# A change to a kernel

A Trainium2 kernel in raw Bass. Each change is traced through the code before it is run; then its result is given, and at the end why.

## The inputs

From the reference program:

~~~python
kernel_name = 'mk_gnn_preln_d4_gnn_r32_c58b31'
~~~

The reference program's inputs, by name, type and shape:

~~~text
x: float32 [50000, 128]
src: int32 [25000]
dst: int32 [25000]
edge_type_9: int32 [25000]
L0_gnn_W_msg: float32 [128, 128]
L0_gnn_b_msg: float32 [128]
L0_gnn_edge_embed: float32 [9, 128]
L0_gnn_W_ih: float32 [384, 128]
L0_gnn_W_hh: float32 [384, 128]
L0_gnn_b_ih: float32 [384]
L0_gnn_b_hh: float32 [384]
L1_gnn_W: float32 [128, 128]
L1_gnn_virtual_node: float32 [1, 128]
L2_gnn_coeffs_t: float32 [3]
L2_gnn_lin_weight: float32 [3, 128, 128]
L2_gnn_lin_bias: float32 [3, 128]
L2_gnn_att_src: float32 [3, 1, 4, 32]
L2_gnn_att_dst: float32 [3, 1, 4, 32]
L3_gnn_W1_l: float32 [128, 128]
L3_gnn_b1: float32 [128]
L3_gnn_W1_r: float32 [128, 128]
L3_gnn_W2_l: float32 [128, 128]
L3_gnn_b2: float32 [128]
L3_gnn_W2_r: float32 [128, 128]
~~~

## The kernel

This version passes the check below. Parts that the changes do not touch are left out, as marked.

~~~python
import concourse.bass as bass
from concourse import mybir
from concourse.alu_op_type import AluOpType as ALU
from contextlib import ExitStack
F32 = mybir.dt.float32
I32 = mybir.dt.int32
BF16 = mybir.dt.bfloat16
ACT = mybir.ActivationFunctionType
AX_X = mybir.AxisListType.X
P = 128
D = 128
NODES = 50000
EDGES = 25000
TILES = 400
NODES_PAD = P * TILES
REAL_P = NODES // TILES
GROUP = 4
GROUPS = TILES // GROUP
COLS = -(-EDGES // P)
EDGES_PAD = P * COLS
RING = 14
HALF = RING // 2
STEPS = COLS // RING
TYPES = 9
WIDE = 144
SLOTS = WIDE - D
# ... lines 27 to 35 left out
CLEAR = 3200
# ... lines 37 to 41 left out
def due(value):
    return not isinstance(value, int) or value > 0
# ... lines 44 to 50 left out
class Ctx:
    def __init__(self, nc, stack):
        self.nc, self.stack, self.sems = nc, stack, []
    def sb(self, name, shape, dt=F32):
        return self.stack.enter_context(self.nc.sbuf_tensor(name, shape, dt))
    def ps(self, name, shape, dt=F32):
        return self.stack.enter_context(self.nc.psum_tensor(name, shape, dt))
    def sem(self, name):
        s = self.stack.enter_context(self.nc.semaphore(name))
        self.sems.append(s)
        return s
    def phase(self):
        self.stack.push(lambda kind, *_: self.clear() if kind is None else None)
        return self.stack.enter_context(self.nc.Block())
    def clear(self):
# ... lines 66 to 82 left out
def rows_by_group(table, width):
    return table.rearrange("(p j) d -> p (j d)", p=P)
def setup(nc, A, K):
    with ExitStack() as st:
        c = Ctx(nc, st)
        cur = c.sb("cur", [P, COLS]); prv = c.sb("prv", [P, COLS]); nxt = c.sb("nxt", [P, COLS])
        cur_i = c.sb("cur_i", [P, COLS], I32); prv_i = c.sb("prv_i", [P, COLS], I32)
        nxt_i = c.sb("nxt_i", [P, COLS], I32); typ_i = c.sb("typ_i", [P, COLS], I32)
        typ = c.sb("typ", [P, COLS]); is_end = c.sb("is_end", [P, COLS]); tmp = c.sb("tmp", [P, COLS])
# ... lines 92 to 103 left out
        head = c.sb("head_cols", [P, COLS]); one = c.sb("one_cols", [P, COLS]); count = c.sb("edge_count", [P, COLS])
        deg = c.sb("edge_deg", [P, COLS]); spare = c.sb("spare_rows", [P, COLS])
        s_ld = c.sem("setup_loaded"); s_z = c.sem("zero_ready"); s_cm = c.sem("carry_mask_ready")
# ... lines 107 to 109 left out
        loads = [
            (cur_i, A["dst"][1:1 + EDGES_PAD].rearrange("(p c) -> p c", p=P)),
            (prv_i, A["dst"][0:EDGES_PAD].rearrange("(p c) -> p c", p=P)),
            (nxt_i, A["dst"][2:2 + EDGES_PAD].rearrange("(p c) -> p c", p=P)),
            (K["src_idx"], A["src"].rearrange("(p c) -> p c", p=P)),
            (typ_i, A["etype"].rearrange("(p c) -> p c", p=P)),
            (iota, A["iota"]), (tri, A["tri"]), (tri_t, A["tri_t"]), (K["ident"], A["ident"]),
            (lw, A["lin_w"]), (lwt, A["lin_wt"]), (coef, A["coef"].partition_broadcast(P)),
            (cols, A["att_cols"]), (blk, A["blk"]), (bm, A["b_msg"]),
            (emb, A["emb"]), (w_msg, A["w_msg"]), (w_ih, A["w_ih"]), (part, A["part"]), (K["w_hh"], A["w_hh"]),
            (bb, A["b_gru"]), (K["w1"], A["w1"]), (K["vn"], A["vn"]), (K["w1l"], A["w1l"]),
            (K["w1r"], A["w1r"]), (K["w2lr"], A["w2lr"]), (K["b1"], A["b1"]),
            (K["b2_bc"], A["b2"].partition_broadcast(P)), (K["real"], A["real"]), (K["valid"], A["valid"]),
            (spare, A["spare"]),
        ]
        @block.sync
        def _(sp):
            for t, src in loads:
                sp.dma_start(t[:], src).then_inc(s_ld, 16)
            sp.wait_ge(s_z, 1)
            for k in range(TILES * WIDE // CLEAR):
                sp.dma_start(rows_by_group(K["ag_wide"], WIDE)[:, k * CLEAR:(k + 1) * CLEAR],
                             K["zero"][:]).then_inc(K["wide_cleared"], 16)
        @block.vector
        def _(v):
            step = stepper(v, s_v)
            v.memset(K["zero"][:], 0.0).then_inc(s_z, 1)
# ... lines 137 to 142 left out
            step(v.tensor_tensor(K["same"][:], prv[:], cur[:], ALU.is_equal))
# ... lines 144 to 149 left out
            step(v.tensor_scalar(head[:], cur[:], cur[:, 0:1], K["same"][:, 0:1], ALU.is_equal, ALU.mult))
# ... lines 151 to 164 left out
            step(v.tensor_tensor_scan(count[:], K["same"][:], one[:], 0.0, ALU.mult, ALU.add))
# ... lines 166 to 169 left out
            step(v.tensor_tensor(K["onehot"][:], typ[:].unsqueeze(2).to_broadcast([P, COLS, 16]),
                                 iota[:].unsqueeze(1).to_broadcast([P, COLS, 16]), ALU.is_equal))
            step(v.tensor_copy(cur_bc[:, 0, :], cur[:, 0:1].to_broadcast([P, P])))
            step(v.tensor_copy(cur_bc[:, 1, :], cur[:, COLS - 1:COLS].to_broadcast([P, P])))
# ... lines 174 to 186 left out
            step(v.scalar_tensor_tensor(K["carry_qp"][:], pt[:, 0:P], cur[:, COLS - 1:COLS], tri[:],
                                        ALU.is_equal, ALU.mult))
            v.tensor_copy(small[:, 5:6], count[:, COLS - 1:COLS]).then_inc(s_cm, 1)
# ... lines 190 to 205 left out
            v.wait_ge(s_cc, 1)
            step(v.tensor_copy(small[:, 6:7], pk[:, 0:1]))
            step(v.scalar_tensor_tensor(deg[:], head[:], small[:, 6:7], count[:], ALU.mult, ALU.add))
            step(v.reciprocal(K["inv_edge"][:], deg[:]))
            step(v.tensor_tensor(tmp[:], K["inv_edge"][:], K["head_end"][:], ALU.mult))
            step(v.tensor_reduce(K["inv_head"][:], tmp[:], AX_X, ALU.max))
        @block.tensor
        def _(pe):
            pe.wait_ge(s_bc, 1)
            pe.transpose(pt[:, 0:P], cur_bc[:, 0, :], K["ident"][:])
            pe.transpose(pt[:, P:2 * P], cur_bc[:, 1, :], K["ident"][:])
            pe.matmul(pu[:, 0:2 * HEADS], w2[:], ab[:, D:XT_W], start=True, stop=True)
            pe.matmul(pu[:, 2 * HEADS:2 * HEADS + XT_W], bias_bc[:], ab[:],
                      start=True, stop=True).then_inc(s_pe, 1)
            pe.wait_ge(s_em, 1)
            pe.matmul(pw[:, 0:3 * D], w_msg[:], w_ih[:], start=True, stop=True)
# ... lines 222 to 228 stand in the diff
    with ExitStack() as st:
        c = Ctx(nc, st)
        n = lambda s: f"{tag}_{s}"
        gi = c.sb(n("gather_idx"), [P, RING], I32)
        si = c.sb(n("scatter_idx"), [P, RING], I32)
        g = c.sb(n("rows"), [P, RING, D])
        h = c.sb(n("norm_rows"), [P, RING, D]) if norm else g
# ... lines 236 to 241 stand in the diff
        carry = c.ps(n("carry"), [P, width])
        s_start = c.sem(n("fix_cleared")); s_clear = c.sem(n("run_cleared")); clears = 1 + (node_stream == "colsum")
        s_gi = c.sem(n("gather_idx_ready")); s_si = c.sem(n("scatter_idx_ready"))
        s_g = K["gather_sems"]
        s_sc = K["scatter_sems"]
        s_bn = c.sem(n("bn_done")); s_mv = c.sem(n("mean_var_done")); s_sd = c.sem(n("std_done"))
        s_rs = c.sem(n("rstd_done")); s_nm = c.sem(n("shift_done")); s_h = c.sem(n("normed"))
        s_run = c.sem(n("run_done")); s_fx, s_out = K["fix_sems"]; s_ca = c.sem(n("carry_done"))
        s_fd = c.sem(n("fixed_done"))
        stream = node_stream is not None
        if stream:
            PER = 7
# ... lines 254 to 260 stand in the diff
        if node_stream == "colsum":
            nr = c.sb(n("node_rn"), [P, PER, GROUP * 2]); nh = c.sb(n("node_h"), [P, PER, GROUP * D])
            acc = c.sb(n("edge_acc"), [P, D]); row = c.sb(n("sum_row"), [1, GROUP * D])
            prow = c.ps(n("node_sum"), [1, GROUP * D]); pcol = c.ps(n("sum_col"), [P, 8])
            s_nr = c.sem(n("node_rn_done")); s_nh = c.sem(n("node_h_done")); s_np = c.sem(n("node_summed"))
            s_ac = c.sem(n("edge_acc_done")); s_row = c.sem(n("row_done")); s_col = c.sem(n("col_done"))
            s_v = c.sem(n("v_done"))
        block = c.phase()
        last_step = STEPS - 1
        if stream:
            @block.sync
            def _(sp):
                rows = rows_by_group(table, D)
                def load(i, m):
                    q = i * PER + m
                    if due(q - PER + 1):
                        if node_stream == "stats":
                            sp.wait_ge(s_nu, q - PER + 1)
                        else:
                            sp.wait_ge(s_nh, (q - PER + 1) * GROUP)
                    sp.dma_start(nx[:, m, :], rows[:, bass.ds(q * (GROUP * D), GROUP * D)]).then_inc(s_nx[m], 16)
# ... lines 282 to 298 stand in the diff
            idx, head_idx = (K["add_idx"], K["head_add_idx"]) if into else (K["dst_idx"], K["head_idx"])
            pool.memset(fix[:], 0.0).then_inc(s_start, 1)
            pool.wait_ge(s_start, 1)
            def gather_index(i, half):
                a = half * HALF
                pool.tensor_copy(gi[:, a:a + HALF], K["src_idx"][:, bass.ds(i * RING + a, HALF)]).then_inc(s_gi, 1)
            def gather(i, k):
                if norm:
                    used, count = s_h, i * RING + k + 1 - RING
                else:
                    used, count = s_run, i * RING + k + 1 - RING
                idx_count = held(pool, reg, i * 2 + k // HALF + 1)
                pool.wait_ge(s_start, 1)
                pool.wait_ge(s_gi, idx_count)
                if due(count):
                    count = held(pool, reg, count)
                    pool.wait_ge(s_start, 1)
                    pool.wait_ge(used, count)
                pool.indirect_dma_start(g[:, k, :], None, table,
# ... lines 318 to 323 left out
            def body(i):
                last = isinstance(i, int) and i == STEPS - 1
                for k in range(RING):
                    if k % HALF == 0:
                        half = k // HALF
                        if not last:
                            for kk in range(k, k + HALF):
                                pool.wait_ge(s_g[kk], g0 + i * 16 + 16)
                            gather_index(i + 1, half)
                        if due(i):
                            for kk in range(k, k + HALF):
                                pool.wait_ge(s_sc[kk], sc0 + i * 16)
                        pool.wait_ge(s_start, 1)
                        pool.tensor_copy(si[:, k:k + HALF],
                                         idx[:, bass.ds(i * RING + k, HALF)]).then_inc(s_si, 1)
                    if not last:
                        gather(i + 1, k)
                    idx_count = held(pool, reg, i * 2 + k // HALF + 1)
                    pool.wait_ge(s_start, 1)
                    pool.wait_ge(s_si, idx_count)
                    if isinstance(i, int) and i == 0 and k == 0 and onehot:
# ... lines 345 to 350 stand in the diff
                            turn = held(pool, reg, sc0 + (i * 16 + 16 if k >= HALF else i * 16))
                            pool.wait_ge(s_start, 1)
                            pool.wait_ge(s_sc[(k - HALF) % RING], turn)
                    pool.indirect_dma_start(sums, bass.IndirectOffsetOnAxis(si[:, k:k + 1], 0),
                                            res[:, k, :], None, bounds_check=NODES_PAD - 1,
                                            oob_is_err=into, compute_op=ALU.add if into else ALU.bypass).then_inc(s_sc[k], 16)
            looped(pool, body, STEPS, last=True)
            for k in range(RING):
                pool.wait_ge(s_sc[k], sc0 + 16 * STEPS)
            head = bass.IndirectOffsetOnAxis(head_idx[:, 0:1], 0)
            if not into:
                pool.indirect_dma_start(fix[:], None, sums, head, bounds_check=NODES_PAD - 1,
                                        oob_is_err=False).then_inc(s_fx, 16)
            pool.wait_ge(s_fd, 1)
            pool.indirect_dma_start(sums, head, fixed[:], None, bounds_check=NODES_PAD - 1,
                                    oob_is_err=into, compute_op=ALU.add if into else ALU.bypass).then_inc(s_out, 16)
            pool.wait_ge(s_out, at["fix_written"] + 16)
        @block.vector
        def _(v):
            reg = v.alloc_register(n("vector_count"))
            v.memset(run[:], 0.0).then_inc(s_clear, 1)
            if node_stream == "colsum":
# ... lines 373 to 375 left out
            def node_group(i, m):
# ... lines 377 to 388 left out
                v.tensor_copy(K["node_mv"][:, bass.ds(q * (2 * GROUP), 2 * GROUP)], nmv[:, m, :]).then_inc(s_nu, 1)
            def body(i):
                for half in (0, 1):
                    a = half * HALF
                    u = i * 2 + half
                    if norm:
# ... lines 395 to 404 left out
                        v.wait_ge(s_sd, u + 1)
                        v.reciprocal(rs[:, a:a + HALF], sd[:, a:a + HALF]).then_inc(s_rs, 1)
                        v.wait_ge(s_rs, u + 1)
                        v.scalar_tensor_tensor(nm[:, a:a + HALF], mv[:, a:a + HALF, 0], -1.0,
                                               rs[:, a:a + HALF], ALU.mult, ALU.mult).then_inc(s_nm, 1)
                    if node_stream == "stats":
                        for m in (range(0, 4) if half == 0 else range(4, PER)):
                            node_group(i, m)
                    for k in range(a, a + HALF):
                        col = i * RING + k
                        if norm:
                            v.wait_ge(s_h, col + 1)
                        else:
                            v.wait_ge(s_g[k], g0 + i * 16 + 16)
                        if due(col):
                            v.wait_ge(s_run, col)
                        if due(i) and not mean:
# ... lines 422 to 433 stand in the diff
                                v.wait_ge(s_sc[k], sc0 + i * 16)
                            v.tensor_scalar(res[:, k, :], run[:, k, :], K["inv_edge"][:, bass.ds(col, 1)], None,
                                            ALU.mult).then_inc(s_res, 1)
                        if node_stream == "colsum":
                            if due(col):
                                v.wait_ge(s_ac, col)
                            v.scalar_tensor_tensor(acc[:], h[:, k, :], K["valid"][:, bass.ds(col, 1)], acc[:],
                                                   ALU.mult, ALU.add).then_inc(s_ac, 1)
            looped(v, body, STEPS)
            if node_stream == "stats":
                for m in range(REST):
                    node_group(STEPS, m)
            if node_stream == "colsum":
                v.wait_ge(s_np, GROUPS)
                v.tensor_copy(row[:], prow[:]).then_inc(s_row, 1)
                v.wait_ge(s_col, 1)
# ... lines 450 to 452 left out
            if not into:
                v.wait_ge(s_fx, at["fix_rows"] + 16)
            if mean:
# ... lines 456 to 459 left out
        if norm:
            @block.scalar
            def _(act):
                reg = act.alloc_register(n("act_count"))
                def node_group(i, m):
# ... lines 465 to 468 left out
                    act.copy(nr[:, m, :], K["node_rn"][:, bass.ds(q * (2 * GROUP), 2 * GROUP)]).then_inc(s_nr, 1)
# ... lines 470 to 475 left out
                def body(i):
                    for half in (0, 1):
# ... lines 478 to 484 left out
                        if node_stream == "colsum":
# ... lines 486 to 488 left out
                        for k in range(a, a + HALF):
                            if due(i):
                                act.wait_ge(s_run, (i - 1) * RING + k + 1)
                                if node_stream == "colsum":
# ... lines 493 to 495 left out
                looped(act, body, STEPS)
                if node_stream == "colsum":
                    for m in range(REST):
                        node_group(STEPS, m)
        @block.tensor
        def _(pe):
            if node_stream == "colsum":
                def node_group(i, m):
                    q = i * PER + m
                    pe.wait_ge(s_nh, q * GROUP + GROUP)
                    start = isinstance(i, int) and i == 0 and m == 0
                    end = isinstance(i, int) and i == STEPS and m == REST - 1
                    pe.matmul(prow[:], K["real"][:, 0:1], nh[:, m, :], start=start, stop=end,
                              skip_group_check=True).then_inc(s_np, 1)
                def body(i):
                    for m in range(PER):
                        node_group(i, m)
                looped(pe, body, STEPS)
                for m in range(REST):
                    node_group(STEPS, m)
                pe.wait_ge(s_row, 1)
                pe.wait_ge(s_ac, COLS)
                for j in range(GROUP):
                    pe.matmul(pcol[:, 0:1], row[0:1, j * D:(j + 1) * D], K["ones"][0:1, 0:1],
# ... lines 520 to 525 stand in the diff
        c = Ctx(nc, st)
        sd = c.sb(f"{tag}_sd", [P, TILES])
        s_sd = c.sem(f"{tag}_sd_done"); s_v = c.sem(f"{tag}_rstd_done")
        block = c.phase()
        mv = K["node_mv"][:].rearrange("p (j t) -> p j t", t=2)
        rn = K["node_rn"][:].rearrange("p (j t) -> p j t", t=2)
        @block.scalar
        def _(act):
            act.activation(sd[:], mv[:, :, 1], ACT.Sqrt, bias=K["eps"][:, 0:1]).then_inc(s_sd, 1)
        @block.vector
        def _(v):
            v.wait_ge(s_sd, 1)
            v.reciprocal(rn[:, :, 0], sd[:]).then_inc(s_v, 1)
            v.wait_ge(s_v, 1)
            v.scalar_tensor_tensor(rn[:, :, 1], mv[:, :, 0], -1.0, rn[:, :, 0], ALU.mult, ALU.mult)
def gru_nodes(nc, K, x_in, x_out):
    with ExitStack() as st:
        c = Ctx(nc, st)
        x = c.sb("gru_x", [P, GROUP, GROUP * D]); ag = c.sb("gru_sum", [P, GROUP, GROUP, WIDE])
# ... lines 545 to 549 left out
        t = c.sb("gru_t", [P, 2, GROUP * D]); u = c.sb("gru_u", [P, 2, GROUP * D])
        nn = c.sb("gru_n", [P, 2, GROUP * D]); d = c.sb("gru_d", [P, 2, GROUP * D])
        e = c.sb("gru_e", [P, 2, GROUP * D]); hw = c.sb("gru_new", [P, 2, GROUP * D])
        xo = c.sb("gru_xo", [P, GROUP, GROUP * D])
        bs = c.sb("gru_bn", [P, GROUP, GROUP, 6]); mv = c.sb("gru_mv", [P, GROUP, 2 * GROUP])
        pA, pB, pO, pR, pZ, pI, pH = (c.ps(f"gru_p{k}", [P, GROUP * D]) for k in "ABORZIH")
        pC = c.ps("gru_pC", [STACK, GROUP * D], BF16)
        s_x = [c.sem(f"gru_x_in{k}") for k in range(GROUP)]
        s_a = [c.sem(f"gru_sum_in{k}") for k in range(GROUP)]
        s_o = [c.sem(f"gru_out{k}") for k in range(GROUP)]
        s_rn = c.sem("gru_rn_done"); s_hn = c.sem("gru_hn_done"); s_ta = c.sem("gru_h_transposed")
        s_tb = c.sem("gru_sum_transposed"); s_tc = c.sem("gru_counts_transposed")
        s_hT = c.sem("gru_hT_done"); s_aT = c.sem("gru_aT_done"); s_cT = c.sem("gru_cT_done")
        s_hi = c.sem("gru_counts_high"); s_lo = c.sem("gru_counts_low")
        s_gr = c.sem("gru_gate_r"); s_gh = c.sem("gru_gate_h"); s_gi = c.sem("gru_gate_i"); s_gz = c.sem("gru_gate_z")
        s_r = c.sem("gru_r_done"); s_z = c.sem("gru_z_done"); s_t = c.sem("gru_t_done"); s_u = c.sem("gru_u_done")
        s_n = c.sem("gru_n_done"); s_d = c.sem("gru_d_done"); s_e = c.sem("gru_e_done"); s_h = c.sem("gru_new_done")
# ... lines 567 to 574 stand in the diff
            def store(q, k):
                sp.wait_ge(s_xo, q + 1)
                sp.dma_start(xw[:, bass.ds(q * W, W)], xo[:, k, :]).then_inc(s_o[k], 16)
            def body(i):
                for k in range(GROUP):
                    q = i * GROUP + k
                    if due(q - GROUP + 1):
                        sp.wait_ge(s_xo, q - GROUP + 1)
                        sp.wait_ge(s_hn, q - GROUP + 1)
                    sp.dma_start(x[:, k, :], xr[:, bass.ds(q * W, W)]).then_inc(s_x[k], 16)
                    if due(q - GROUP + 1):
                        sp.wait_ge(s_tb, q - GROUP + 1)
# ... lines 587 to 592 stand in the diff
            for q in range(GROUPS - 3, GROUPS):
# ... lines 594 to 599 stand in the diff
            def normalise(i, q, k):
                pool.tensor_copy(rn[:, k, :], K["node_rn"][:, bass.ds(q * (2 * GROUP), 2 * GROUP)]).then_inc(s_rn, 1)
                n1 = held(pool, reg, q + 1)
                pool.wait_ge(s_k, 1)
                pool.wait_ge(s_rn, n1)
                n2 = held(pool, reg, i * 16 + 16)
                pool.wait_ge(s_k, 1)
                pool.wait_ge(s_x[k], n2)
                if due(q - 1):
                    n3 = held(pool, reg, q - 1)
                    pool.wait_ge(s_k, 1)
                    pool.wait_ge(s_ta, n3)
                for j in range(GROUP):
                    ins = pool.tensor_scalar(hn[:, k % 2, j * D:(j + 1) * D], x[:, k, j * D:(j + 1) * D],
                                             rn[:, k, 2 * j:2 * j + 1], rn[:, k, 2 * j + 1:2 * j + 2],
                                             ALU.mult, ALU.add)
                ins.then_inc(s_hn, 1)
            def mix(q, b):
# ... lines 618 to 620 left out
                pool.wait_ge(s_z, q + 1)
# ... lines 622 to 630 left out
            looped(pool, body, GROUPS // GROUP)
            mix(GROUPS - 2, 0)
            mix(GROUPS - 1, 1)
        @block.scalar
        def _(act):
            def gates(q, b):
# ... lines 637 to 645 left out
                act.activation(z[:, b, :], pZ[:], ACT.Sigmoid, bias=K["b_rz"][:, 1:2]).then_inc(s_z, 1)
            def copies(q, b):
                act.wait_ge(s_tb, q + 1)
                if due(q - 1):
                    act.wait_ge(s_gz, q - 1)
                act.activation(aT[:, b, :], pB[:], ACT.Identity).then_inc(s_aT, 1)
                act.wait_ge(s_ta, q + 1)
                if due(q - 1):
                    act.wait_ge(s_d, q - 1)
                act.activation(hT[:, b, :], pA[:], ACT.Relu).then_inc(s_hT, 1)
            def body(i):
                for k in range(GROUP):
                    q = i * GROUP + k
                    copies(q, k % 2)
                    if due(q):
                        gates(q - 1, (k - 1) % 2)
            looped(act, body, GROUPS // GROUP)
            gates(GROUPS - 1, 1)
        @block.vector
# ... lines 665 to 670 stand in the diff
                             for a in (0, STACK // 2))
                v.wait_ge(s_a[k], i * 16 + 16)
                if due(q - 1):
                    v.wait_ge(s_tc, q - 1)
                v.tensor_copy(high, counts).then_inc(s_hi, 1)
                v.wait_ge(s_hi, q + 1)
                v.tensor_tensor(low, counts, high, ALU.subtract).then_inc(s_lo, 1)
            def new(q, b):
                v.wait_ge(s_e, q + 1)
                if due(q - 1):
                    v.wait_ge(s_to, q - 1)
                v.tensor_tensor(hw[:, b, :], e[:, b, :], nn[:, b, :], ALU.add).then_inc(s_h, 1)
            def copy_counts(q, b):
                v.wait_ge(s_tc, q + 1)
                if due(q - 1):
                    v.wait_ge(s_gz, q - 1)
                v.tensor_copy(cT[:, b, :], pC[:]).then_inc(s_cT, 1)
# ... lines 688 to 701 left out
            def stats(q, k):
# ... lines 703 to 713 left out
                v.tensor_copy(K["node_mv"][:, bass.ds(q * (2 * GROUP), 2 * GROUP)], mv[:, k, :]).then_inc(s_st, 1)
            def body(i):
                for k in range(GROUP):
# ... lines 717 to 726 left out
                    if due(q - 1):
                        stats(old, ok)
            looped(v, body, GROUPS // GROUP, peel=2)
            new(GROUPS - 2, 0)
            add(0, GROUPS - 2, GROUP - 2, (GROUPS // GROUP - 1) * 16)
            n_input(GROUPS - 1, 1)
            stats(GROUPS - 2, GROUP - 2)
            new(GROUPS - 1, 1)
            add(0, GROUPS - 1, GROUP - 1, (GROUPS // GROUP - 1) * 16)
            stats(GROUPS - 1, GROUP - 1)
        @block.tensor
        def _(pe):
            ident = K["ident"]
            def turn_sums(i, q, k):
# ... lines 741 to 743 left out
                for j in range(GROUP):
                    ins = pe.transpose(pB[:, j * D:(j + 1) * D], ag[:, k, j, 0:D], ident[:])
# ... lines 746 to 760 left out
            def gates(q, b, more=True):
# ... lines 762 to 764 left out
                for p, g, parts, done, free in ((pR, 0, "hic", s_gr, s_r), (pH, 2, "h", s_gh, s_t),
                                                (pI, 2, "ic", s_gi, s_u), (pZ, 1, "hic", s_gz, s_z)):
# ... lines 767 to 773 left out
                    if p is pR and more:
                        turn_counts(q + 1, 1 - b)
                    if p is pH and due(q):
# ... lines 777 to 793 left out
            looped(pe, body, GROUPS // GROUP)
            gates(GROUPS - 1, 1, more=False)
            back(GROUPS - 1, 1)
def gin_nodes(nc, K, x_in, x_out):
    with ExitStack() as st:
        c = Ctx(nc, st)
        W = GROUP * D
        x = c.sb("gin_x", [P, GROUP, W]); ag = c.sb("gin_sum", [P, GROUP, W])
        rn = c.sb("gin_rn", [P, GROUP, 2 * GROUP]); hn = c.sb("gin_hn", [P, 2, W]); tr = c.sb("gin_t", [P, 2, W])
        tT = c.sb("gin_tT", [P, 2, W]); xo = c.sb("gin_xo", [P, GROUP, W])
        bs = c.sb("gin_bn", [P, 2, GROUP, 6]); mv = c.sb("gin_mv", [P, 2, GROUP, 2])
        sd = c.sb("gin_sd", [P, 2, GROUP]); rs = c.sb("gin_rs", [P, 2, GROUP]); nm = c.sb("gin_nm", [P, 2, GROUP])
        h2 = c.sb("gin_h2", [P, 2, W]); h2T = c.sb("gin_h2T", [P, 2, W])
        xt = c.sb("gin_xt", [P, GROUP, GROUP, XT_W]); ad = c.sb("gin_ad", [P, GROUP, GROUP, HEADS])
        pA = [c.ps(f"gin_pA{b}", [P, W]) for b in range(2)]; pB = [c.ps(f"gin_pB{b}", [P, W]) for b in range(2)]
        pC = [c.ps(f"gin_pC{b}", [P, W]) for b in range(2)]; pD = [c.ps(f"gin_pD{b}", [P, 2, XT_W]) for b in range(2)]
# ... lines 810 to 818 left out
        xr, ar, xw = rows_by_group(x_in, D), rows_by_group(K["ag"], D), rows_by_group(x_out, D)
        xtw, adw = rows_by_group(K["xt"], XT_W), rows_by_group(K["ad"], HEADS)
        N = GROUPS // GROUP
        @block.sync
        def _(sp):
            def body(i):
                for k in range(GROUP):
# ... lines 826 to 828 left out
                    sp.dma_start(x[:, k, :], xr[:, bass.ds(q * W, W)]).then_inc(s_x[k], 16)
                    sp.dma_start(ag[:, k, :], ar[:, bass.ds(q * W, W)]).then_inc(s_a[k], 16)
# ... lines 831 to 836 left out
        def _(pool):
            reg = pool.alloc_register("gin_pool")
            def normalise(i, q, k):
                pool.tensor_copy(rn[:, k, :], K["node_rn"][:, bass.ds(q * (2 * GROUP), 2 * GROUP)]).then_inc(s_rn, 1)
# ... lines 841 to 875 left out
            normalise_new(GROUPS - 2, GROUP - 2)
            normalise_new(GROUPS - 1, GROUP - 1)
        @block.scalar
        def _(act):
# ... lines 880 to 890 left out
            def store_x(q, k):
                act.wait_ge(s_xo, q + 1)
                act.dma_start(xw[:, bass.ds(q * W, W)], xo[:, k, :]).then_inc(s_o[k], 16)
            def store_xt(q, k):
                act.wait_ge(s_ad, q + 1)
                act.dma_start(xtw[:, bass.ds(q * (GROUP * XT_W), GROUP * XT_W)].rearrange("p (j w) -> p j w", w=XT_W),
                             xt[:, k, :, :]).then_inc(s_xs[k], 16)
                act.dma_start(adw[:, bass.ds(q * (GROUP * HEADS), GROUP * HEADS)].rearrange("p (j w) -> p j w", w=HEADS),
# ... lines 899 to 912 left out
            deviation(GROUPS - 1, 1)
            for q in range(GROUPS - 3, GROUPS):
                turned_new(q, q % 2)
            for q in range(GROUPS - 2, GROUPS):
                store_x(q, q % GROUP)
            for q in range(GROUPS - 5, GROUPS):
                store_xt(q, q % GROUP)
        @block.vector
        def _(v):
            reg = v.alloc_register("gin_vector")
            v.memset(sd[:], 1.0).then_inc(s_k, 1)
            def add_sums(i, q, k):
# ... lines 925 to 928 left out
                v.scalar_tensor_tensor(tr[:, k % 2, :], hn[:, k % 2, :], 0.0, ag[:, k, :], ALU.max, ALU.add).then_inc(s_tr, 1)
# ... lines 930 to 936 left out
            def stats(q, k):
# ... lines 938 to 968 left out
            def body(i):
                for k in range(GROUP):
                    q = i * GROUP + k
                    add_sums(i, q, k)
                    if due(q):
                        add(q - 1, (k - 1) % GROUP, (i if k >= 1 else i - 1) * 16)
                        stats(q - 1, (k - 1) % GROUP)
# ... lines 976 to 980 left out
            last = GROUPS - 1
            add(last, GROUP - 1, (N - 1) * 16)
            stats(last, GROUP - 1)
            scale(last, 1)
            for q in range(GROUPS - 4, GROUPS):
                rows(q, q % GROUP, (N - 1) * 16)
        @block.tensor
        def _(pe):
# ... lines 989 to 1029 left out
            for q in range(GROUPS - 3, GROUPS):
                turn_new(q, q % 2)
                transform(q, q % 2)
def gat_gather(nc, K, G):
    at = earlier(K, gathered=16 * STEPS, scattered=16 * STEPS)
    g0, sc0 = at["gathered"], at["scattered"]
    with ExitStack() as st:
# ... lines 1037 to 1044 left out
        def _(pool):
# ... lines 1046 to 1048 left out
            def body(i):
                for k in range(RING):
                    if k % HALF == 0:
# ... lines 1052 to 1056 left out
                        pool.tensor_copy(gi[:, k:k + HALF], K["src_idx"][:, bass.ds(i * RING + k, HALF)]).then_inc(s_gi, 1)
                        pool.tensor_copy(di[:, k:k + HALF], K["dst_row"][:, bass.ds(i * RING + k, HALF)]).then_inc(s_di, 1)
# ... lines 1059 to 1071 left out
            looped(pool, body, STEPS)
        @block.scalar
        def _(act):
            def body(i):
                for k in range(RING):
                    act.wait_ge(s_start, 1)
                    act.wait_ge(s_g[k], g0 + i * 16 + 16)
                    act.copy(G["rows"][:, bass.ds(i * RING + k, 1), :].rearrange("p a w -> p (a w)"),
                             g[:, k, :]).then_inc(s_cp, 1)
            looped(act, body, STEPS)
        @block.vector
        def _(v):
            def body(i):
                for k in range(RING):
                    v.wait_ge(s_g[k], g0 + i * 16 + 16)
                    v.wait_ge(s_a[k], sc0 + i * 16 + 16)
                    v.tensor_tensor(G["alpha"][:, bass.ds(i * RING + k, 1), :].rearrange("p a w -> p (a w)"),
                                    g[:, k, D:D + HEADS], a[:, k, :], ALU.add).then_inc(s_al, 1)
            looped(v, body, STEPS)
def gat_weights(nc, K, G):
    with ExitStack() as st:
        c = Ctx(nc, st)
        pen = c.sb("gat_pen", [P, COLS]); d = c.sb("gat_drop", [P, COLS, HEADS])
# ... lines 1095 to 1098 left out
        def _(v):
            step = stepper(v, s_v)
            step(v.scalar_tensor_tensor(al[:], al[:], 0.2, al[:], ALU.mult, ALU.max))
            step(v.tensor_scalar(pen[:], K["same"][:], -1.0, FAR, ALU.add, ALU.mult))
# ... lines 1103 to 1105 left out
            step(v.tensor_tensor(d[:, 1:COLS, :], top[:, 0:COLS - 1, :], top[:, 1:COLS, :], ALU.subtract))
# ... lines 1107 to 1110 left out
            step(v.tensor_tensor(rescale[:], rescale[:], K["same"][:].unsqueeze(2).to_broadcast([P, COLS, HEADS]), ALU.mult))
            for h in range(HEADS):
                step(v.tensor_tensor_scan(al[:, :, h], rescale[:, :, h], w[:, :, h], 0.0, ALU.mult, ALU.add))
            for o, src in ((G["head_den"], al), (G["head_top"], top)):
                step(v.tensor_tensor(d[:], src[:], K["head_end"][:].unsqueeze(2).to_broadcast([P, COLS, HEADS]), ALU.mult))
                step(v.tensor_reduce(o[:], d[:].rearrange("p c h -> p h c"), AX_X, ALU.add))
            step(v.tensor_copy(G["tail_den"][:], al[:, COLS - 1, :]))
            step(v.tensor_copy(G["tail_top"][:], top[:, COLS - 1, :]))
# ... lines 1119 to 1125 left out
def gat_sum(nc, K, G, x):
    at = earlier(K, scattered=16 * STEPS, fix_written=16)
    sc0 = at["scattered"]
    with ExitStack() as st:
        c = Ctx(nc, st)
        si = c.sb("gsum_idx", [P, RING], I32); run = c.sb("gsum_run", [P, RING, D]); tmp = c.sb("gsum_tmp", [P, 2, D])
# ... lines 1132 to 1139 left out
        s_t = c.sem("gsum_rescaled"); s_run = c.sem("gsum_run_done"); s_res = c.sem("gsum_result_done")
# ... lines 1141 to 1148 left out
        def spread(col):
            return col.unsqueeze(2).to_broadcast([P, HEADS, HD])
        @block.gpsimd
        def _(pool):
            reg = pool.alloc_register("gsum_pool")
            def body(i):
                for k in range(RING):
                    if k % HALF == 0:
# ... lines 1157 to 1160 left out
                        pool.tensor_copy(si[:, k:k + HALF],
                                         K["add_idx_whole"][:, bass.ds(i * RING + k, HALF)]).then_inc(s_si, 1)
# ... lines 1163 to 1174 left out
            looped(pool, body, STEPS)
            for k in range(RING):
                pool.wait_ge(s_sc[k], sc0 + 16 * STEPS)
# ... lines 1178 to 1187 left out
        def _(v):
            v.memset(run[:], 0.0).then_inc(s_clear, 1)
            v.memset(hd[:], 0.0).then_inc(s_clear, 1)
            v.wait_ge(s_clear, 2)
            def body(i):
                if due(i):
                    v.wait_ge(s_run, i * RING)
                rows = G["rows"][:, bass.ds(i * RING, RING), 0:D].rearrange("p c (h e) -> p c h e", h=HEADS)
                w = G["weight"][:, bass.ds(i * RING, RING), :].unsqueeze(3).to_broadcast([P, RING, HEADS, HD])
                v.tensor_tensor(wr[:].rearrange("p c (h e) -> p c h e", h=HEADS), rows, w, ALU.mult).then_inc(s_w, 1)
                v.wait_ge(s_w, i + 1)
                for k in range(RING):
                    col = i * RING + k
                    rescale = G["rescale"][:, bass.ds(col, 1), :].rearrange("p a h -> p (a h)")
                    rden = G["alpha"][:, bass.ds(col, 1), :].rearrange("p a h -> p (a h)")
                    if due(col):
                        v.wait_ge(s_run, col)
                    v.tensor_tensor(heads(tmp[:, k % 2, :]), heads(run[:, (k - 1) % RING, :]), spread(rescale),
                                    ALU.mult).then_inc(s_t, 1)
                    if due(col):
                        v.wait_ge(s_hd, col)
                        v.scalar_tensor_tensor(hd[:], run[:, (k - 1) % RING, :], K["head_end"][:, bass.ds(col - 1, 1)],
                                               hd[:], ALU.mult, ALU.add).then_inc(s_hd, 1)
                    else:
                        v.tensor_copy(hd[:], run[:, RING - 1, :]).then_inc(s_hd, 1)
                    v.wait_ge(s_t, col + 1)
                    v.tensor_tensor(run[:, k, :], tmp[:, k % 2, :], wr[:, k, :], ALU.add).then_inc(s_run, 1)
                    v.wait_ge(s_run, col + 1)
                    if due(i):
                        v.wait_ge(s_sc[k], sc0 + i * 16)
                    v.tensor_tensor(heads(res[:, k, :]), heads(run[:, k, :]), spread(rden), ALU.mult).then_inc(s_res, 1)
            looped(v, body, STEPS)
            step = stepper(v, s_v)
            v.wait_ge(s_hd, COLS)
            step(v.scalar_tensor_tensor(hd[:], run[:, RING - 1, :], K["head_end"][:, COLS - 1:COLS], hd[:],
# ... lines 1223 to 1245 left out
        def _(pe):
# ... lines 1247 to 1255 left out
            for h in range(HEADS):
                pe.matmul(pc[:, h * HD:(h + 1) * HD], ge[:, h, :], run[:, RING - 1, h * HD:(h + 1) * HD],
# ... lines 1258 to 1261 left out
def sage_first(nc, K, x_in, u_out, y_out):
    with ExitStack() as st:
        c = Ctx(nc, st)
        W = GROUP * D
        x = c.sb("s1_x", [P, GROUP, W]); ag = c.sb("s1_sum", [P, GROUP, W]); rn = c.sb("s1_rn", [P, GROUP, 2 * GROUP])
        hn = c.sb("s1_hn", [P, 2, W]); hT = c.sb("s1_hT", [P, 2, W])
        aT = c.sb("s1_aT", [P, 2, W]); hA = c.sb("s1_h1", [P, 2, W]); xb = c.sb("s1_xb", [P, GROUP, W])
        uo = c.sb("s1_u", [P, GROUP, W]); yo = c.sb("s1_y", [P, GROUP, W])
        pA = c.ps("s1_pA", [P, W]); pB = c.ps("s1_pB", [P, W]); pC = c.ps("s1_pC", [P, W])
        pU = [c.ps(f"s1_pU{b}", [P, W]) for b in range(2)]; pY = [c.ps(f"s1_pY{b}", [P, W]) for b in range(2)]
# ... lines 1272 to 1278 left out
        xr, ar = rows_by_group(x_in, D), rows_by_group(K["ag"], D)
        uw, yw = rows_by_group(u_out, D), rows_by_group(y_out, D)
        N = GROUPS // GROUP
        @block.sync
        def _(sp):
            def store(q, k):
                sp.wait_ge(s_u, q + 1)
                sp.dma_start(uw[:, bass.ds(q * W, W)], uo[:, k, :]).then_inc(s_uo[k], 16)
                sp.wait_ge(s_y, q + 1)
                sp.dma_start(yw[:, bass.ds(q * W, W)], yo[:, k, :]).then_inc(s_yo[k], 16)
            def body(i):
                for k in range(GROUP):
# ... lines 1291 to 1294 left out
                    sp.dma_start(x[:, k, :], xr[:, bass.ds(q * W, W)]).then_inc(s_x[k], 16)
                    sp.dma_start(ag[:, k, :], ar[:, bass.ds(q * W, W)]).then_inc(s_a[k], 16)
# ... lines 1297 to 1299 left out
            for q in range(GROUPS - 3, GROUPS):
# ... lines 1301 to 1305 left out
        def _(pool):
            reg = pool.alloc_register("s1_pool")
            def body(i):
                for k in range(GROUP):
                    q = i * GROUP + k
                    pool.tensor_copy(rn[:, k, :], K["node_rn"][:, bass.ds(q * (2 * GROUP), 2 * GROUP)]).then_inc(s_rn, 1)
# ... lines 1312 to 1333 left out
        def _(act):
# ... lines 1335 to 1349 left out
            copy_u(GROUPS - 1, GROUP - 1, (N - 1) * 16)
        @block.vector
        def _(v):
# ... lines 1353 to 1368 left out
            add(GROUPS - 1, GROUP - 1, (N - 1) * 16)
        @block.tensor
        def _(pe):
# ... lines 1372 to 1381 left out
            def body(i):
                for k in range(GROUP):
# ... lines 1384 to 1394 left out
                    for j in range(GROUP):
                        ins = pe.transpose(pB[:, j * D:(j + 1) * D], ag[:, k, j * D:(j + 1) * D], K["ident"][:])
# ... lines 1397 to 1404 left out
            second(GROUPS - 1, GROUP - 1)
def program(nc, A, out):
    with ExitStack() as st:
        c = Ctx(nc, st)
        K = {"counts": dict(gathered=0, scattered=0, fix_rows=0, fix_written=0)}
        for name, shape in (("ident", [P, P]), ("ones", [P, 1]), ("eps", [P, 1]), ("real", [P, 1]), ("valid", [P, COLS]),
                            ("same", [P, COLS]), ("carry_qp", [P, P]), ("carry_pq", [P, P]),
                            ("node_mv", [P, 2 * TILES]), ("node_rn", [P, 2 * TILES]), ("inv_edge", [P, COLS]), ("inv_head", [P, 1]),
                            ("head_end", [P, COLS]),
                            ("w_in", [P, 3 * D]), ("w_hh", [P, 3 * D]),
                            ("b_rz", [P, 2]), ("b_n", [P, 2]), ("w1", [P, D]), ("vn", [P, 1]), ("v_col", [P, 1]),
                            ("w_cat", [P, XT_W]), ("xt_bias", [P, XT_W]), ("w1l", [P, D]), ("w1r", [P, D]),
                            ("w2lr", [P, 2 * D]), ("b1", [P, 1]), ("b2_bc", [P, D])):
            K[name] = c.sb(name, shape)
        K["emb_in"] = c.sb("emb_in", [STACK, 3 * D], BF16)
        for name in ("src_idx", "dst_idx", "add_idx", "add_idx_whole", "dst_row"):
            K[name] = c.sb(name, [P, COLS], I32)
        K["gather_sems"] = [c.sem(f"gathered{k}") for k in range(RING)]
        K["scatter_sems"] = [c.sem(f"scattered{k}") for k in range(RING)]
        K["fix_sems"] = [c.sem("fix_rows"), c.sem("fix_written")]
        K["head_idx"] = c.sb("head_idx", [P, 1], I32); K["head_add_idx"] = c.sb("head_add_idx", [P, 1], I32)
        def dram(name, width):
            return nc.dram_tensor(name, [NODES_PAD, width], F32, kind="Internal").ap()
        K["ag_wide"], K["ag"] = dram("sums_wide", WIDE), dram("sums", D)
        K["xt"], K["ad"] = dram("gat_rows_t", XT_W), dram("gat_alpha_t", HEADS)
        x1, x2, u = (dram(n, D) for n in ("x1", "x2", "u_rows"))
        K["wide_cleared"] = c.sem("wide_cleared")
        with ExitStack() as s0:
# ... lines 1433 to 1439 stand in the diff
        edge_pass(nc, K, "e1", x1, K["ag"], D, True, "colsum")
        gin_nodes(nc, K, x1, x2)
        with ExitStack() as s2:
            G = {"rows": s2.enter_context(nc.sbuf_tensor("edge_rows", [P, COLS, XT_W], F32))}
            for name in ("alpha", "top", "rescale", "weight"):
                G[name] = s2.enter_context(nc.sbuf_tensor("edge_" + name, [P, COLS, HEADS], F32))
            for name in ("head_den", "head_top", "tail_den", "tail_top"):
                G[name] = s2.enter_context(nc.sbuf_tensor(name, [P, HEADS], F32))
            gat_gather(nc, K, G)
            gat_weights(nc, K, G)
            gat_sum(nc, K, G, x2)
        edge_pass(nc, K, "e3", x2, K["ag"], D, True, "stats", mean=True)
        finish_stats(nc, K, "f3")
        sage_first(nc, K, x2, u, out)
        edge_pass(nc, K, "e4", u, out, D, False, mean=True, into=True)
def kernel(**inputs):
    import numpy as np
    import concourse.bacc as bacc
    from concourse.bass_utils import run_bass_kernel_spmd as run
# ... lines 1459 to 1464 left out
    arrays = {
# ... lines 1466 to 1474 left out
        "real": (q < NODES // TILES).astype(np.float32)[:, None],
        "valid": (e < EDGES).astype(np.float32).reshape(P, COLS),
        "spare": (NODES + (e % COLS % HALF) * P + e // COLS).astype(np.float32).reshape(P, COLS),
# ... lines 1478 to 1494 left out
    A = {k[3:]: nc.dram_tensor(k, v.shape, mybir.dt.from_np(v.dtype), kind="ExternalInput").ap()
         for k, v in arrays.items()}
    out = nc.dram_tensor("out_rows", [NODES_PAD, D], F32, kind="ExternalOutput").ap()
    program(nc, A, out)
    r = run(nc, [arrays], core_ids=[0])
    return r.results[0]["out_rows"][:NODES]
~~~

## The check

Each version is built for the chip and then run in the instruction-level simulator with its race detector on. The run must end, and the outputs must be finite and agree with the reference within bounds. A version can fail by a data race, a semaphore race, a deadlock, NaN or inf, wrong values, a read of memory that it has not written, or a refusal by the build. The simulator fills memory that was never written with NaN and refuses most reads of bytes that still belong to an earlier tile.

## Change 1, to the kernel above

~~~diff
--- before.py
+++ after.py
@@ -222,7 +222,7 @@
             pe.matmul(pe_[0:STACK, 0:3 * D], emb[:], w_ih[:], start=True, stop=True).then_inc(s_gw, 1)
             pe.wait_ge(s_cm, 1)
             pe.matmul(pk[:, 0:1], K["carry_qp"][:], small[:, 5:6], start=True, stop=True).then_inc(s_cc, 1)
-def edge_pass(nc, K, tag, table, sums, width, norm, node_stream=None, mean=False, into=False, clear=None):
+def edge_pass(nc, K, tag, table, sums, width, norm, node_stream=None, mean=False, into=False):
     onehot = width > D
     at = earlier(K, gathered=16 * STEPS, scattered=16 * STEPS, fix_rows=0 if into else 16, fix_written=16)
     g0, sc0 = at["gathered"], at["scattered"]
@@ -236,6 +236,7 @@
         run = c.sb(n("run"), [P, RING, width])
         res = c.sb(n("mean"), [P, RING, width]) if mean else run
         s_res = c.sem(n("mean_done")) if mean else None
+        s_hot = c.sem(n("counts_done")) if onehot else None
         bs = c.sb(n("bn"), [P, RING, 6]); mv = c.sb(n("mean_var"), [P, RING, 2])
         sd = c.sb(n("std"), [P, RING]); rs = c.sb(n("rstd"), [P, RING]); nm = c.sb(n("shift"), [P, RING])
         fix = c.sb(n("fix"), [P, width]); fixed = c.sb(n("fixed"), [P, width])
@@ -254,7 +255,7 @@
             REST = GROUPS - STEPS * PER
             nx = c.sb(n("node_rows"), [P, PER, GROUP * D])
             s_nx = [c.sem(n(f"node_loaded{m}")) for m in range(PER)]
-            s_nu = c.sem(n("node_used")); s_clr = c.sem(n("cleared"))
+            s_nu = c.sem(n("node_used"))
         if node_stream == "stats":
             nbn = c.sb(n("node_bn"), [P, PER, GROUP, 6]); nmv = c.sb(n("node_mv"), [P, PER, GROUP * 2])
             s_nb = c.sem(n("node_bn_done")); s_nmv = c.sem(n("node_mv_done"))
@@ -282,17 +283,9 @@
                 def body(i):
                     for m in range(PER):
                         load(i, m)
-                    if clear is not None and due(i):
-                        sp.dma_start(rows_by_group(clear, D)[:, bass.ds(i * CLEAR - CLEAR, CLEAR)],
-                                     K["zero"][:]).then_inc(s_clr, 16)
                 looped(sp, body, STEPS)
                 for m in range(REST):
                     load(STEPS, m)
-                if clear is not None:
-                    for k in range(STEPS - 1, TILES * D // CLEAR):
-                        sp.dma_start(rows_by_group(clear, D)[:, k * CLEAR:(k + 1) * CLEAR],
-                                     K["zero"][:]).then_inc(s_clr, 16)
-                    sp.wait_ge(s_clr, 16 * (TILES * D // CLEAR))
         @block.gpsimd
         def _(pool):
             reg = pool.alloc_register(n("pool_count"))
@@ -345,6 +338,8 @@
                         pool.wait_ge(K["wide_cleared"], 16 * (TILES * WIDE // CLEAR))
                     run_count = held(pool, reg, i * RING + k + 1)
                     pool.wait_ge(s_start, 1)
+                    if onehot:
+                        pool.wait_ge(s_hot, run_count)
                     pool.wait_ge(s_res if mean else s_run, run_count)
                     if into:
                         if k >= HALF or due(i):
@@ -422,12 +417,14 @@
                             v.wait_ge(s_sc[k], sc0 + i * 16)
                         same = K["same"][:, bass.ds(col, 1)]
                         prev = run[:, (k - 1) % RING, :]
+                        v.scalar_tensor_tensor(run[:, k, 0:D], prev[:, 0:D], same, h[:, k, :],
+                                               ALU.mult, ALU.add).then_inc(s_run, 1)
                         if onehot:
+                            if due(col):
+                                v.wait_ge(s_hot, col)
                             v.scalar_tensor_tensor(run[:, k, D:width], prev[:, D:width], same,
                                                    K["onehot"][:, bass.ds(col, 1), :].rearrange("p a t -> p (a t)"),
-                                                   ALU.mult, ALU.add)
-                        v.scalar_tensor_tensor(run[:, k, 0:D], prev[:, 0:D], same, h[:, k, :],
-                                               ALU.mult, ALU.add).then_inc(s_run, 1)
+                                                   ALU.mult, ALU.add).then_inc(s_hot, 1)
                         if mean:
                             v.wait_ge(s_run, col + 1)
                             if due(i):
@@ -520,6 +517,8 @@
                               start=(j == 0), stop=False)
                 pe.matmul(pcol[:, 0:1], acc[:], K["ones"][:, 0:1], start=False, stop=True).then_inc(s_col, 1)
             pe.wait_ge(s_run, COLS)
+            if onehot:
+                pe.wait_ge(s_hot, COLS)
             pe.matmul(carry[:], K["carry_qp"][:], run[:, RING - 1, :], start=True, stop=True).then_inc(s_ca, 1)
 def finish_stats(nc, K, tag):
     with ExitStack() as st:
@@ -567,8 +566,10 @@
         s_to = c.sem("gru_new_transposed"); s_xo = c.sem("gru_xo_done"); s_bn = c.sem("gru_bn_done")
         s_mv = c.sem("gru_mv_done"); s_st = c.sem("gru_stats_done")
         s_k = c.sem("gru_const")
+        zero = c.sb("gru_zero", [P, GROUP * D]); s_zero = c.sem("gru_zero_ready"); s_clr = c.sem("gru_cleared")
         block = c.phase()
         xr, ar, xw = rows_by_group(x_in, D), rows_by_group(K["ag_wide"], WIDE), rows_by_group(x_out, D)
+        clear = rows_by_group(K["ag"], D)
         W = GROUP * D
         @block.sync
         def _(sp):
@@ -587,6 +588,9 @@
                         sp.wait_ge(s_lo, q - GROUP + 1)
                     sp.dma_start(ag[:, k, :, :], ar[:, bass.ds(q * (GROUP * WIDE), GROUP * WIDE)]
                                  .rearrange("p (j w) -> p j w", w=WIDE)).then_inc(s_a[k], 16)
+                    if not due(q):
+                        sp.wait_ge(s_zero, 1)
+                    sp.dma_start(clear[:, bass.ds(q * W, W)], zero[:]).then_inc(s_clr, 16)
                     if due(q - 2):
                         store(q - 3, (k - 3) % GROUP)
             looped(sp, body, GROUPS // GROUP)
@@ -594,6 +598,7 @@
                 store(q, q % GROUP)
             for k in range(GROUP):
                 sp.wait_ge(s_o[k], 16 * (GROUPS // GROUP))
+            sp.wait_ge(s_clr, 16 * GROUPS)
         @block.gpsimd
         def _(pool):
             reg = pool.alloc_register("gru_pool")
@@ -665,6 +670,7 @@
         def _(v):
             reg = v.alloc_register("gru_vector")
             v.tensor_copy(ident_b[:], K["ident"][:]).then_inc(s_k, 1)
+            v.memset(zero[:], 0.0).then_inc(s_zero, 1)
             def split(i, q, k):
                 counts = ag[:, k, :, D:WIDE].unsqueeze(2).to_broadcast([P, GROUP, SPLIT, SLOTS])
                 high, low = (cb[:, k % 2, :, a:a + STACK // 2].rearrange("p j (n t) -> p j n t", t=SLOTS)
@@ -1433,7 +1439,7 @@
             K["onehot"] = s0.enter_context(nc.sbuf_tensor("onehot", [P, COLS, 16], F32))
             K["zero"] = s0.enter_context(nc.sbuf_tensor("zero", [P, CLEAR], F32))
             setup(nc, A, K)
-            edge_pass(nc, K, "e0", A["x"], K["ag_wide"], WIDE, True, "stats", clear=K["ag"])
+            edge_pass(nc, K, "e0", A["x"], K["ag_wide"], WIDE, True, "stats")
         finish_stats(nc, K, "f0")
         gru_nodes(nc, K, A["x"], x1)
         finish_stats(nc, K, "f1")
~~~

### Trace

1. The diff, hunk by hunk.
- Signature of `edge_pass`: the parameter `clear` goes.
- New semaphore `s_hot`, made only when `onehot` (width 144, pass e0).
- `s_clr` is dropped from the stream semaphores of `edge_pass`.
- The sync block of `edge_pass` loses its zero DMAs into `K["ag"]` and the wait on them.
- Pool: an extra `pool.wait_ge(s_hot, run_count)` ahead of each scatter.
- Vector: the node-row sum `run[:, k, 0:D]` is now issued first with `s_run`. The count columns `run[:, k, D:width]` come second, behind a wait on `s_hot`, and increment `s_hot`.
- Tensor: `pe.wait_ge(s_hot, COLS)` before the carry matmul.
- `gru_nodes`: new tile `gru_zero` [128, 512] fp32, semaphores `s_zero` and `s_clr`, and view `clear` of `K["ag"]`.
- `gru_nodes` sync: a wait on `s_zero` at the first group, a zero DMA per group, and a final wait on `s_clr`.
- `gru_nodes` vector: a memset of `zero`.
- `program`: the e0 call loses `clear=K["ag"]`.

2. Signature and callers. The printed calls are e0, e1, e3 and e4. Only e0 passed `clear=`, and that argument is removed. `s_clr` in `edge_pass` appeared only in the removed lines, and `s_nu` stays defined for `node_group` and `load`.

3. Waits that leave with the removed sync block. `sp.wait_ge(s_clr, 256)` covered only the zero DMAs into `K["ag"]`. The node loads that remain on the queue are guarded by `s_nx[m]`, whose consumers in e0 are in the vector block; their lines are partly left out but untouched. `K["zero"]` is still read by the 18 clears of `ag_wide` in `setup` (57600 / 3200 = 18). Could that tile be freed while those DMAs read it? At i = 0, k = 0 the pool waits `K["wide_cleared"]` for 288 = 16 * 18 inside e0, before the stack `s0` closes. The full count means every engine has landed.

4. Vector counts, column 0. COLS = ceil(25000 / 128) = 196, RING = 14, STEPS = 14. With i = 0, k = 0, `prev` is `run[:, 13, :]`, zeroed by `v.memset(run[:], 0.0).then_inc(s_clear, 1)`. The wait on that memset is not among the printed lines; the earlier order read the same bytes first. The D sum makes `s_run` 1; `due(0)` is false; the count sum makes `s_hot` 1.

5. Column 1. `v.wait_ge(s_run, 1)` precedes the D sum, which reads `run[:, 0, 0:128]`. Is `run[:, 0, 128:144]` visible when the second sum reads it? The Trainium skill's VectorE page warns that back-to-back instructions on that engine do not make a read after a write safe without a semaphore. `v.wait_ge(s_hot, col)` with col = 1 stands between the count sum of column 0 and that of column 1, so the read is ordered by completion.

6. Middle trip and last. At i = 7, k = 0, col = 98: `prev` is slot 13, written at col 97; `s_hot` reaches 98 only with that write. Overwriting slot 0 needs the scatter of col 84 to be finished: `v.wait_ge(s_sc[k], sc0 + i * 16)` stands ahead of both sums, since `mean` is false in e0, and both follow it on the one vector queue. At i = 13, k = 13, col = 195, the sums leave `s_run` and `s_hot` at 196. Each count increment follows a wait on the previous one, so no two increments can satisfy a wait ambiguously.

7. Scatter source. The DMA reads all 144 columns of `res[:, k, :]`, which is `run` here. Could it start after `s_run` but before the counts are written? The pool now waits both `s_hot` and `s_run` for i * 14 + k + 1. `run_count` comes from one `held` call, then `pool.wait_ge(s_start, 1)`, then the two waits. No other `held` rewrites `reg` between them, since `turn = held(...)` sits below and only under `into`. The body of `held` is left out; the printed lines show no rewrite.

8. Other readers of `run` and `h`. The carry matmul reads slot 13 at width 144 after `s_run` 196 and `s_hot` 196. The scalar block waits `s_run` for (i - 1) * 14 + k + 1 before overwriting `h[:, k, :]`; `h` is read only by the D sum, which still carries `s_run`. `K["onehot"]` is not rewritten. Can the engines block each other? The vector's `s_hot` wait depends only on its own earlier sum, so it adds no cycle. `s_hot` is made before `c.phase()`, as the other phase semaphores are.

9. Operands of the moved sum. In, scalar and out are SBUF and start at partition 0; widths are 16, 1, 16 and 16. The operands are those of the old instruction, and only the order and the increment changed.

10. `gru_zero`. It takes 2048 bytes per partition. The pool of tiles in e0's scope (`onehot` 196 * 16 * 4 = 12544 bytes, `zero` 12800 bytes) is gone by then, so the growth is small. Who writes the bytes first? `v.memset(zero[:], 0.0).then_inc(s_zero, 1)`, the second vector instruction, with nothing from sync ahead of it.

11. First sync trip. For i = 0, k = 0, q = 0: `not due(0)` is true, so sync waits `s_zero` 1 before the zero DMA. This presumes trip 0 runs with a Python integer; the body of `looped` is left out, but `due(q - GROUP + 1)` in the same body needs it too. For q = 1 and later the wait is skipped. Is a later DMA still ordered after the memset? The sync sequencer passed the wait before issuing them, which is an issue-after-wait order and needs no completion order among DMAs. The vector reaches the memset after one `tensor_copy`, so no deadlock arises.

12. Coverage of the clear. `clear` has shape [128, 51200], as 400 * 128 = 51200. Group q covers columns 512 q to 512 q + 511; q runs 0 to 99, so the last slice ends at 51200. Shapes agree: [128, 512] against [128, 512]. The source tile is never rewritten, so DMAs in flight together do no harm. Destinations are disjoint.

13. Order against users of `K["ag"]`. In e0 the sums go to `ag_wide`, and the gru loads read `ag_wide`; printed gru lines touch `ag` only through `clear`. The first other user is e1, which scatters rows into it. `sp.wait_ge(s_clr, 16 * GROUPS)` asks for 1600, and 25 trips of 4 DMAs give 100 * 16 = 1600. A total count over all DMAs on one semaphore is safe, because only full completion reaches it. Is 1600 out of line? `s_sc` accumulates 224 per pass over e0, e1, the two attention passes, e3 and e4, reaching 1344. So nothing printed speaks against it.

14. Semaphore total. The gru phase gains two over about forty, plus 31 shared ones; the Trainium skill gives 256 per core.

15. Weighing. No fault was found. The riskiest new access is the scatter's read of `run[:, k, 128:144]` once `s_run` no longer follows the count sum; `pool.wait_ge(s_hot, run_count)` closes it, and `pe.wait_ge(s_hot, COLS)` does so for the carry. The moved clear is closed by the wait for 1600. The left-out `held` and `looped` remain the small uncertainty. The forecast is a pass.

Verdict before the run: it passes the check (chance of passing: 90 in 100).

### Result

The version passed the check.

## Why change 1 passed

A near version failed with a data race:

~~~text
RaceCondition: Single-core race (core 0)
READ(e0_run) without proper synchronization with prior op WRITE(e0_run) which is DVE instruction #1803, but this READ is only synchronized with DVE instructions through #1802.
[cut]
~~~

From that version to this one:

~~~diff
--- before.py
+++ after.py
@@ -518,4 +518,6 @@
                 pe.matmul(pcol[:, 0:1], acc[:], K["ones"][:, 0:1], start=False, stop=True).then_inc(s_col, 1)
             pe.wait_ge(s_run, COLS)
+            if onehot:
+                pe.wait_ge(s_hot, COLS)
             pe.matmul(carry[:], K["carry_qp"][:], run[:, RING - 1, :], start=True, stop=True).then_inc(s_ca, 1)
 def finish_stats(nc, K, tag):
@@ -565,5 +567,5 @@
         s_mv = c.sem("gru_mv_done"); s_st = c.sem("gru_stats_done")
         s_k = c.sem("gru_const")
-        zero = c.sb("gru_zero", [P, GROUP * D]); s_z = c.sem("gru_zero_ready"); s_clr = c.sem("gru_cleared")
+        zero = c.sb("gru_zero", [P, GROUP * D]); s_zero = c.sem("gru_zero_ready"); s_clr = c.sem("gru_cleared")
         block = c.phase()
         xr, ar, xw = rows_by_group(x_in, D), rows_by_group(K["ag_wide"], WIDE), rows_by_group(x_out, D)
@@ -588,5 +590,5 @@
                                  .rearrange("p (j w) -> p j w", w=WIDE)).then_inc(s_a[k], 16)
                     if not due(q):
-                        sp.wait_ge(s_z, 1)
+                        sp.wait_ge(s_zero, 1)
                     sp.dma_start(clear[:, bass.ds(q * W, W)], zero[:]).then_inc(s_clr, 16)
                     if due(q - 2):
@@ -669,5 +671,5 @@
             reg = v.alloc_register("gru_vector")
             v.tensor_copy(ident_b[:], K["ident"][:]).then_inc(s_k, 1)
-            v.memset(zero[:], 0.0).then_inc(s_z, 1)
+            v.memset(zero[:], 0.0).then_inc(s_zero, 1)
             def split(i, q, k):
                 counts = ag[:, k, :, D:WIDE].unsqueeze(2).to_broadcast([P, GROUP, SPLIT, SLOTS])
~~~

The weak spot is a completion signal that no longer covers a whole row. In e0, slot 13 of `run` is written by two vector instructions: the sum over columns 0 to 127 with `then_inc(s_run, 1)`, then the counts in columns 128 to 143 with `then_inc(s_hot, 1)`. The carry matmul reads `run[:, RING - 1, :]`, all 144 columns. In the old order the counts came first, so `s_run` reaching 196 came from the later of the two. Now it is reached with the counts of column 195 outstanding.

`pe.wait_ge(s_hot, COLS)` closes this, as `pool.wait_ge(s_hot, run_count)` does for the scatters.

The near version lacked the tensor wait. It also bound the zero tile's semaphore to `s_z`, over the gate's `s_z`, so the memset's increment would have counted toward `pool.wait_ge(s_z, q + 1)`. That is a second fault, in `gru_nodes`, and the shown message does not concern it. Its message reports a READ of `e0_run` against DVE write #1803, synchronized only through #1802. That fits the first sum as #1802 and the counts as #1803. The message does not name the reader, but the added wait is the only difference in e0 between the two versions, and it stands right before the carry matmul.

The rule, from the code and the message: within one phase, with no barrier between, another engine's read of the output of several vector instructions must wait on an increment that covers the last of them. The Trainium skill's big-picture page supports it: engines run in parallel and synchronize only through semaphores. What a chip does was not run.

The trace in hindsight. The forecast was right. Step 8 decided it: it paired the 144-wide carry read with `s_run` 196 and `s_hot` 196; step 7 did the same for the scatters. The words of step 8 that `h` is read only by the D sum do not hold for e1, where the sum into `acc` reads it too. The recounts hold: 16 * 18 = 288, 25 * 4 * 16 = 1600, 6 * 224 = 1344, and 196 for the last column. Steps 4, 7 and 11 left doubts on omitted lines: the wait on the `run` memset, the body of `held`, and whether trip 0 of `looped` has a Python integer. The pass settles these in the simulator only.

To carry over. When one row's write is split over two vector instructions with separate semaphores, or their order is swapped, list each engine that reads the whole row and check that each one waits on an increment that covers the later write.
